# A change to a kernel

A Trainium2 kernel in raw Bass. Each change is traced through the code before it is run; then its result is given, and at the end why.

## The inputs

From the reference program:

~~~python
kernel_name = 'mk_gnn_preln_d2_gnn_r32_57a91c'
~~~

The reference program's inputs, by name, type and shape:

~~~text
x: float32 [50000, 128]
src: int32 [50000]
dst: int32 [50000]
edge_attr_4: float32 [50000, 4]
edge_weight: float32 [50000]
L0_gnn_ln1_g: float32 [128]
L0_gnn_ln1_b: float32 [128]
L0_gnn_Wq: float32 [128, 128]
L0_gnn_bq: float32 [128]
L0_gnn_Wk: float32 [128, 128]
L0_gnn_bk: float32 [128]
L0_gnn_Wv: float32 [128, 128]
L0_gnn_bv: float32 [128]
L0_gnn_We: float32 [128, 4]
L0_gnn_Wskip: float32 [128, 128]
L0_gnn_bskip: float32 [128]
L0_gnn_Wbeta: float32 [1, 384]
L0_gnn_ln2_g: float32 [128]
L0_gnn_ln2_b: float32 [128]
L0_gnn_W1: float32 [512, 128]
L0_gnn_b1: float32 [512]
L0_gnn_W2: float32 [128, 512]
L0_gnn_b2: float32 [128]
L1_gnn_W1_w: float32 [128, 128]
L1_gnn_W1_b: float32 [128]
~~~

## The kernel

This version passes the check below. Parts that the changes do not touch are left out, as marked.

~~~python
from contextlib import ExitStack, contextmanager
import numpy as np
import concourse.bass as bass
from concourse import mybir
F32 = mybir.dt.float32
I32 = mybir.dt.int32
U16 = mybir.dt.uint16
BF16 = mybir.dt.bfloat16
ALU = mybir.AluOpType
ACT = mybir.ActivationFunctionType
AX = mybir.AxisListType
P = 128
D = 128
H = 4
# ... lines 15 to 17 left out
G = 8
GR = G * P
# ... lines 20 to 26 left out
EPS = 1e-5
# ... lines 28 to 30 left out
def at_least(eng, sem, value):
    if isinstance(value, int) and value <= 0:
        return
    eng.wait_ge(sem, value)
def hold(eng, sem):
    eng.sem_inc(sem, 1)
def pipeline(eng, n, depth, half, ways=2, between=()):
    between = dict(between)
    def at(g):
        return (g, g % ways, g // ways) if 0 <= g < n else None
    start, end = -(-(depth - 1) // ways) + 1, (n - 1) // ways
    assert end > start and all(step < ways * start for step in between)
    for step in range(ways * start):
        if step in between:
            between[step]()
        half(*[at(step - d) for d in range(depth)])
    with eng.Fori(start, end) as i:
        for odd in range(ways):
            half(*[(ways * i + (odd - d), (odd - d) % ways, i + (odd - d) // ways) for d in range(depth)])
    for step in range(ways * end, n + depth - 1):
        half(*[at(step - d) for d in range(depth)])
def in_full(n, half, ways=2):
# ... lines 53 to 65 left out
def build(nc, x, src, dst, ea, ln1g, ln1b, wq, bq, wk, bk, wv, bv, we, wskip, bskip, wbeta,
          ln2g, ln2b, w1, b1, w2, b2, wl, bl, out):
    N, E = x.shape[0], src.shape[0]
    NGN = -(-N // GR)
# ... lines 70 to 75 left out
    assert NGN == NGE
    assert N >= 3 * GR and NGE >= 4 and E % 16 == 0 and N < 65536 and TE <= 512 and HI <= 512
    def first_row(g):
        return N - GR if isinstance(g, int) and g == NGN - 1 else g * GR
# ... lines 80 to 96 left out
    with ExitStack() as top:
        def sb(name, shape, dt=F32, ctx=top):
            return ctx.enter_context(nc.sbuf_tensor(name, shape, dt))
        def sem(name, ctx=top):
            return ctx.enter_context(nc.semaphore(name))
        @contextmanager
        def phase():
# ... lines 104 to 107 left out
            with ExitStack() as ctx:
                yield ctx, lambda name, shape, dt=F32: sb(name, shape, dt, ctx), sem_of_phase
            nc.clear_and_free_semaphores(made)
            nc.all_engine_barrier()
        held = sem("held")
        ident = sb("ident", [P, P])
        tri = sb("tri", [P, P])
        ones = sb("ones", [P, P])
        src_col = sb("src_col", [P, TE], I32)
        dst_col = sb("dst_col", [P, TE], I32)
# ... lines 118 to 124 stand in the diff
        wkv_t = sb("wkv_t", [P, D + DV])
        wsk_t = sb("wsk_t", [P, D + 1])
        w1_t = sb("w1_t", [P, FF])
        w2_t = sb("w2_t", [P, 4, D])
        wl_t = sb("wl_t", [P, D])
        wea = sb("wea", [P, G, D + DV])
        bq_row = sb("bq_row", [P, D])
        b2_row = sb("b2_row", [3, D])
        bkv = sb("bkv", [P, 2, D])
        we_sb = sb("we_sb", [ED, D])
        b1_col = sb("b1_col", [P, 4])
        ones3 = sb("ones3", [3, P], BF16)
        b2_parts = sb("b2_parts", [3, 4 * D], BF16)
        bl_row = sb("bl_row", [P, D])
        wa_row = sb("wa_row", [P, D])
        half_neg = sb("half_neg", [P, 512])
        headmap = sb("headmap", [H2, D])
        fix_at = sb("fix_at", [RB, NB], I32)
        through = sb("through", [P, TE])
        node_row = sb("node_row", [P, NGN, G], I32)
        dinv = sb("dinv", [P, NGN, G])
        with phase() as (ctx, t, s):
# ... lines 147 to 185 left out
            thr_set, rows_set = s("thr_set"), s("rows_set")
            ea_copied, we_t, colsum_t = s("ea_copied"), s("we_t"), s("colsum_t")
            loads = [(raw[:, n, :], w) for n, w in enumerate((wq, wk, wv, wskip))]
            loads += [(raw[:, 4:8, :], w1.rearrange("(c p) k -> p c k", p=P)), (raw[:, 8, :], wl), (raw2[:], w2), (rawe[:], we)]
            loads += [(gcol[:, n:n + 1], v.unsqueeze(1)) for n, v in enumerate((ln1g, ln2g))]
            loads += [(bcol[:, n:n + 1], v.unsqueeze(1)) for n, v in enumerate((ln1b, ln2b))]
            loads += [(b1raw[:, n:n + 1], b1[n * P:(n + 1) * P].unsqueeze(1)) for n in range(4)]
            loads += [(brow[:, n, :], v.unsqueeze(0).broadcast_to([P, D])) for n, v in enumerate((bq, bk, bv, bskip, b2, bl))]
            loads += [(wb[:].rearrange("p a b -> p (a b)"), wbeta.broadcast_to([P, 3 * D]))]
# ... lines 195 to 210 stand in the diff
                    if load:
                        g, slot, use = load
                        at_least(sp, h_ready, 2 * (g - WAYS + 1))
                        hold(sp, held)
                        rows = x[bass.ds(first_row(g), GR), :].rearrange("(p t) d -> p t d", t=G)
                        sp.dma_start(x_sb[:, slot], rows).then_inc(x_in[slot], 16)
                        if isinstance(g, int):
                            for to, of in loads[4 * g:4 * g + 4]:
                                sp.dma_start(to, of).then_inc(weights_in, 16)
                    if old:
                        g, slot, use = old
                        if isinstance(g, int) and g == NGN - 1:
                            sp.wait_ge(z_out[(g - 1) % 2], 16 * ((g - 1) // 2 + 1))
                        sp.wait_ge(za_ready, g + 1)
                        hold(sp, held)
                        sp.wait_ge(zd_ready, g + 1)
                        hold(sp, held)
                        rows = z_table[bass.ds(first_row(g), GR), :].rearrange("(p t) d -> p t d", t=G)
                        sp.dma_start(rows, z_sb[:, slot % 2]).then_inc(z_out[slot % 2], 16)
                pipeline(sp, NGN, 5, lambda load, a, b, c, old: half(load, old), WAYS)
                for n in range(2):
# ... lines 232 to 317 stand in the diff
                def _(sp):
                    nodes_a_sync(sp)
                    sp.wait_ge(rows_set, 3)
                    for table, rows in ((dst16, d16), (pen_f, pf), (pen_b, pb)):
                        sp.dma_start(table.rearrange("(b r e) -> r b e", b=NB, r=RB), rows[:]).then_inc(rows_out, 16)
                    sp.wait_ge(thr_set, 1)
                    for b in range(NB):
                        sp.dma_start(through_d[b * RB:(b + 1) * RB].unsqueeze(1), thr[:, b:b + 1]).then_inc(thr_out, 16)
                    sp.wait_ge(thr_out, 16 * NB)
# ... lines 327 to 346 left out
                def _(pool):
# ... lines 348 to 352 left out
                    chain.mark(g.memset(half_neg[:], -0.5))
# ... lines 354 to 489 left out
        with phase() as (ctx, t, s):
# ... lines 491 to 529 left out
            with block:
# ... lines 531 to 543 left out
                def _(sp):
                    def half(ahead, new, old):
                        if ahead:
# ... lines 547 to 549 left out
                            rows = z_table[bass.ds(first_row(g), GR), :].rearrange("(p t) d -> p t d", t=G)
                            sp.dma_start(zn[:, slot], rows).then_inc(zn_in[slot], 16)
                        if new:
# ... lines 553 to 555 left out
                            sp.dma_start(dst_sb[:, slot], dst16[bass.ds(g * GR, GR)].unsqueeze(0).broadcast_to([P, GR])).then_inc(dst_in[slot], 16)
                            at_least(sp, scanned, 3 * (g - 1))
                            hold(sp, held)
                            for to, of in ((penf_sb, pen_f), (penb_sb, pen_b)):
                                rows = of[bass.ds(g * GR, GR)].rearrange("(t e) -> t e", t=G).unsqueeze(1).broadcast_to([G, H, P])
                                sp.dma_start(to[:, slot], rows).then_inc(pen_in[slot], 16)
                        if old:
# ... lines 563 to 565 left out
                            rows = rows0[bass.ds(g * GR, GR), :].rearrange("(t p) c -> p t c", p=P)
                            sp.dma_start(rows, rows_sb[:, slot]).then_inc(stored[slot], 16)
# ... lines 568 to 571 left out
                            rows = skip_table[bass.ds(first_row(g), GR), :].rearrange("(p t) d -> p t d", t=G)
                            sp.dma_start(rows, skip_sb[:, slot]).then_inc(skip_out[slot], 16)
# ... lines 574 to 684 left out
                def _(act):
# ... lines 686 to 694 left out
                    def copy_nodes(g, slot, use, n):
                        act.wait_ge(node_turned, 4 * g + n + 1)
                        at_least(act, node_skipped, 4 * g + n - 1)
                        a.activation(zn_t[:, n % 2].rearrange("p a b -> p (a b)"), p_tr[1][:, 0:2 * P], ACT.Copy, bias=1.0).then_inc(node_copied, 1)
# ... lines 699 to 706 left out
                    def half(new, old):
# ... lines 708 to 712 left out
                        if old:
# ... lines 714 to 716 left out
                            a.activation(weight[:], below[:], ACT.Exp, scale=SCALE).then_inc(weighted, 1)
# ... lines 718 to 752 left out
                def _(dve):
# ... lines 754 to 796 left out
                    def half(new, old):
                        if new:
                            g, slot, use = new
                            at_least(dve, ea_turned, g - 1)
                            v.tensor_copy(metag[:, slot, :, 0:META], meta[:, bass.ds(g * G, G)]).then_inc(meta_ready, 1)
                            v.tensor_copy(lohig[:, slot], lohi[:, bass.ds(g * G, G)]).then_inc(meta_ready, 1)
                        if old:
                            scan(*old)
                            dve.wait_ge(meta_ready, 2 * old[0] + 2)
                            compare(*old, 0)
                        for u in range(4):
                            if new:
                                score(*new, u)
                            if old:
                                message(*old, u)
                                if u < 3:
                                    compare(*old, u + 1)
# ... lines 814 to 837 left out
        with phase() as (ctx, t, s):
            ps = lambda name: ctx.enter_context(nc.psum_tensor(name, [P, 512], F32))
            WAYS = 4
            x_sb = t("xb", [P, WAYS, G, D])
            agg = t("agg", [P, WAYS, G, ROW0])
            at_n = t("at_n", [P, WAYS, G], I32)
            norm = t("normb", [P, WAYS, 2, G])
            h_sb, skip_sb = t("hb", [P, WAYS, G, D]), t("skipb", [P, WAYS, G, D + 1])
# ... lines 846 to 886 left out
            def load_table(eng, table, cols):
                eng.dma_start(cols[:, 0:NGN - 1, :], table[0:(NGN - 1) * GR].rearrange("(g p t) -> p g t", p=P, t=G)).then_inc(tables_in, 16)
                eng.dma_start(cols[:, NGN - 1, :], table[N - GR:N].rearrange("(p t) -> p t", t=G)).then_inc(tables_in, 16)
# ... lines 890 to 895 left out
            def tables_sync(sp):
                sp.wait_ge(rows_set, HB)
                for b in range(HB):
                    n = min(P, HI - b * P)
                    for table, rows in ((node_row_d, row_i), (dinv_d, dinv_r)):
                        sp.dma_start(table[b * P * P:(b * P + n) * P].rearrange("(h l) -> h l", l=P), rows[0:n, b, :]).then_inc(tables_out, 16)
# ... lines 902 to 940 left out
            def join_scalar(act):
# ... lines 942 to 945 left out
                a.activation(decay[:], decay[:], ACT.Exp, scale=SCALE).then_inc(act_x, 1)
                a.activation(gain[:], gain[:], ACT.Exp, scale=SCALE).then_inc(act_x, 1)
            def join_scalar_late(act):
                a = nc.scalar
                act.wait_ge(copied, 4)
                a.activation(wf[:], wf[:], ACT.Exp, scale=SCALE).then_inc(act_x, 1)
                a.activation(wb_[:], wb_[:], ACT.Exp, scale=SCALE).then_inc(act_x, 1)
                act.wait_ge(tables_out, 32 * HB)
                load_table(act, dinv_d, dinv)
            def join_vector(dve):
# ... lines 956 to 1010 left out
                for o, rows, w in ((joined, first_r, wf), (part, before_r, wb_)):
                    chain.mark(v.tensor_tensor(o[:, :, D:MSG], rows[:, :, D:MSG], w[:], ALU.mult))
                    for b in range(NB):
                        chain.mark(v.tensor_tensor(o[:, b, 0:D].rearrange("r (h c) -> r h c", h=H), rows[:, b, 0:D].rearrange("r (h c) -> r h c", h=H),
# ... lines 1015 to 1018 left out
            def flow(eng, half, between=()):
                def split(*groups):
                    half(*[(v[0], v[1] % 2, 2 * v[2] + v[1] // 2, v[1], v[2]) if v else None for v in groups])
                pipeline(eng, NGN, 7, split, WAYS, between)
            block = nc.Block()
            with block:
                @block.sync
                def _(sp):
                    def half(load, fetch, prep, gating, mlp, ending, last):
                        if load:
                            g, slot, use, ring, lap = load
                            at_least(sp, S["xxl_ready"], g - WAYS + 1)
                            hold(sp, held)
                            rows = x[bass.ds(first_row(g), GR), :].rearrange("(p t) d -> p t d", t=G)
                            sp.dma_start(x_sb[:, ring], rows).then_inc(x_in[ring], 16)
                            rows = skip_table[bass.ds(first_row(g), GR), :].rearrange("(p t) d -> p t d", t=G)
                            sp.dma_start(skip_sb[:, ring], rows).then_inc(skip_in[ring], 16)
                        if ending:
                            g, slot, use, *_ = ending
                            if isinstance(g, int) and g == NGN - 1:
                                sp.wait_ge(x1_out[1 - slot], 16 * ((g - 1) // 2 + 1))
                            sp.wait_ge(S["y_ready"], 2 * g + 2)
                            hold(sp, held)
                            rows = bass.ds(first_row(g), GR)
                            sp.dma_start(x1_table[rows, :].rearrange("(p t) d -> p t d", t=G), x1_sb[:, slot]).then_inc(x1_out[slot], 16)
                        if last:
                            g, slot, use, *_ = last
                            if isinstance(g, int) and g == NGN - 1:
                                sp.wait_ge(h2_out[1 - slot], 16 * ((g - 1) // 2 + 1))
                            sp.wait_ge(S["h2_ready"], g + 1)
                            hold(sp, held)
                            sp.dma_start(h2_table[bass.ds(first_row(g), GR), :].rearrange("(p t) d -> p t d", t=G), h2_sb[:, slot]).then_inc(h2_out[slot], 16)
                    ends_sync(sp)
                    flow(sp, half, {2: lambda: tables_sync(sp)})
                    for n in range(2):
                        sp.wait_ge(x1_out[n], 16 * ((NGN - n + 1) // 2))
                        sp.wait_ge(h2_out[n], 16 * ((NGN - n + 1) // 2))
                @block.gpsimd
                def _(pool):
                    def index(g, ring, lap):
                        at_least(pool, agg_in[ring], 16 * G * lap)
                        nc.gpsimd.tensor_copy(at_n[:, ring], node_row[:, bass.ds(g, 1), :].rearrange("p a t -> p (a t)")).then_inc(S["at_ready"], 1)
                    def gather(ring, tiles):
                        for k in tiles:
                            pool.indirect_dma_start(out=agg[:, ring, k], out_offset=None, in_=rows0,
                                                    in_offset=bass.IndirectOffsetOnAxis(ap=at_n[:, ring, k:k + 1], axis=0)).then_inc(agg_in[ring], 16)
                    def half(load, fetch, prep, gating, mlp, ending, last):
                        if load:
                            g, slot, use, ring, lap = load
                            index(g, ring, lap)
                        if fetch:
                            g, slot, use, ring, lap = fetch
                            at_least(pool, S["base_ready"], g - WAYS + 1)
                            pool.wait_ge(S["at_ready"], g + 1)
                            hold(pool, held)
                            gather(ring, range(G))
                        if gating:
                            g, slot, use, *_ = gating
                            pool.wait_ge(S["var2"], g + 1)
                            at_least(pool, S["z2_ready"], 2 * (g - 1))
                            at_least(pool, S["z2_more"], g - 1)
                            nc.gpsimd.tensor_tensor(norm2[:, slot, 0], var2[:], half_neg[:, 0:G], ALU.pow).then_inc(S["rstd2"], 1)
                        if ending:
                            g, slot, use, *_ = ending
                            pool.wait_ge(S["var3"], g + 1)
                            at_least(pool, S["h2_ready"], g - 1)
                            nc.gpsimd.tensor_tensor(norm3[:, slot, 0], var3[:], half_neg[:, 0:G], ALU.pow).then_inc(S["rstd3"], 1)
# ... lines 1086 to 1088 left out
                def _(pe):
# ... lines 1090 to 1104 left out
                    def down(g, q):
                        at_least(pe, S["y_ready"], 2 * (g - 1) + q + 1)
                        pe.wait_ge(S["f1_copied"], 8 * g + 4 * q + 4)
                        hold(pe, held)
# ... lines 1109 to 1113 left out
                    def half(load, fetch, prep, gating, mlp, ending, last):
                        if mlp:
                            for q in range(2):
                                turn_z2(mlp[0], mlp[1], q)
                            for q in range(2):
                                up(mlp[0], q)
                            for q in range(2):
                                down(mlp[0], q)
# ... lines 1122 to 1124 left out
                def _(act):
                    a = nc.scalar
                    def h_of(g, slot, use, ring, lap, tiles):
                        if 0 in tiles:
                            act.wait_ge(x_in[ring], 16 * (lap + 1))
                            act.wait_ge(S["tab_ready"], g + 1)
                            at_least(act, S["base_ready"], g - WAYS + 1)
                        for k in tiles:
                            last = a.activation(h_sb[:, ring, k], x_sb[:, ring, k], ACT.Relu, bias=norm[:, ring, 1, k:k + 1], scale=norm[:, ring, 0, k:k + 1])
                        if G - 1 in tiles:
                            last.then_inc(S["h_ready"], 1)
                    def z2_of(g, slot, ring, q):
                        act.wait_ge(S["norm2_ready"], g + 1)
                        at_least(act, S["z2_turned"], 2 * (g - 1) + q + 1)
                        for k in range(4 * q, 4 * q + 4 - q):
                            last = a.activation(z2[:, k], x_l[:, slot, k], ACT.Identity, bias=norm2[:, slot, 1, k:k + 1], scale=norm2[:, slot, 0, k:k + 1])
# ... lines 1141 to 1145 left out
                    def relu(g, q, c):
                        act.wait_ge(S["f1_done"], 8 * g + 4 * q + c + 1)
                        a.activation(act1[:, q, c], p_f1[c][:, :], ACT.Relu, bias=b1_col[:, c:c + 1]).then_inc(S["f1_copied"], 1)
                    def h2_of(g, slot, use, tiles):
# ... lines 1150 to 1152 left out
                        for k in tiles:
                            last_ = a.activation(h2_sb[:, slot, k, 0:D], x1_sb[:, slot, k], ACT.Relu, bias=norm3[:, slot, 3, k:k + 1], scale=norm3[:, slot, 2, k:k + 1])
                        if G - 1 in tiles:
                            a.activation(h2_sb[:, slot, :, D], norm3[:, slot, 4], ACT.Copy).then_inc(S["h2_ready"], 1)
                    def half(load, fetch, prep, gating, mlp, ending, last):
                        if gating:
                            act.wait_ge(S["logit_ready"], gating[0] + 1)
                            a.activation(gate_e[:], logit[:, gating[1]], ACT.Exp, scale=-1.0).then_inc(S["gate_exp"], 1)
                        if mlp:
                            copy_z2(mlp[0], 0)
                            copy_z2(mlp[0], 1)
                        if last:
                            h2_of(last[0], last[1], last[2], range(2))
                        for q in range(2):
                            if mlp:
                                at_least(act, S["f2_done"], 2 * (mlp[0] - 1) + q + 1)
                            for c in range(4):
                                if mlp:
                                    relu(mlp[0], q, c)
                                if last and c % 2 == 1:
                                    h2_of(last[0], last[1], last[2], (2 + 2 * q + c // 2,))
                        if last:
                            h2_of(last[0], last[1], last[2], range(6, G))
                        if fetch:
                            h_of(*fetch, range(G))
                        if gating:
                            z2_of(gating[0], gating[1], gating[3], 0)
                            z2_of(gating[0], gating[1], gating[3], 1)
# ... lines 1181 to 1183 left out
                def _(dve):
                    v = nc.vector
                    def evacuate(g, slot, use, ring, q):
                        if q == 0:
                            at_least(dve, x1_out[slot], 16 * use)
                            at_least(dve, S["h2_ready"], g - 1)
                        dve.wait_ge(S["f2_done"], 2 * g + q + 1)
                        dve.wait_ge(S["xxl_ready"], g + 1)
                        v.tensor_tensor(x1_sb[:, slot, 4 * q:4 * q + 4].rearrange("p a b -> p (a b)"), p_f2[q][:, :],
                                        x_xl[:, ring, 4 * q:4 * q + 4].rearrange("p a b -> p (a b)"), ALU.add).then_inc(S["y_ready"], 1)
                    def half(load, fetch, prep, gating, mlp, ending, last):
# ... lines 1195 to 1201 stand in the diff
                        if gating:
                            g, slot, use, ring, lap = gating
                            dve.wait_ge(S["gate_exp"], g + 1)
                            v.tensor_scalar(gate_1[:], gate_e[:], 1.0, None, ALU.add).then_inc(S["gates"], 1)
                            dve.wait_ge(S["gates"], 3 * g + 1)
                            v.reciprocal(gate[:], gate_1[:]).then_inc(S["gates"], 1)
                            dve.wait_ge(S["gates"], 3 * g + 2)
                            v.tensor_scalar(stay[:], gate[:], -1.0, 1.0, ALU.mult, ALU.add).then_inc(S["gates"], 1)
                            dve.wait_ge(S["gates"], 3 * g + 3)
                            v.tensor_tensor(keep[:], recip[:, slot], stay[:].unsqueeze(2).broadcast_to([P, G, H]), ALU.mult).then_inc(S["keep_ready"], 1)
                            dve.wait_ge(S["keep_ready"], 2 * g + 1)
                            v.tensor_tensor(base[:].rearrange("p t (h c) -> p t h c", h=H), agg[:, ring, :, 0:D].rearrange("p t (h c) -> p t h c", h=H),
                                            keep[:].unsqueeze(3).broadcast_to([P, G, H, C]), ALU.mult).then_inc(S["keep_ready"], 1)
                            dve.wait_ge(S["keep_ready"], 2 * g + 2)
                            dve.wait_ge(S["h_ready"], g + 1)
                            v.tensor_tensor(base[:], base[:], h_sb[:, ring], ALU.add).then_inc(S["base_ready"], 1)
# ... lines 1218 to 1220 left out
                            for k in range(G):
                                last_ = v.scalar_tensor_tensor(x_l[:, slot, k], skip_sb[:, ring, k, 0:D], gate[:, k:k + 1], base[:, k], ALU.mult, ALU.add)
                            last_.then_inc(S["xl_ready"], 1)
                            dve.wait_ge(S["xl_ready"], g + 1)
                            for k in range(G):
                                last_ = v.bn_stats(six2[:, k], x_l[:, slot, k])
                            last_.then_inc(S["bn2"], 1)
                            dve.wait_ge(S["bn2"], 2 * g + 1)
                            hold(dve, held)
                            for k in range(G):
                                last_ = v.bn_aggr(mv2[:, k], six2[:, k])
# ... lines 1232 to 1234 left out
                            v.tensor_scalar(var2[:], mv2[:, :, 1], EPS, None, ALU.add).then_inc(S["var2"], 1)
                        if ending:
                            g, slot, use, ring, lap = ending
                            dve.wait_ge(S["y_ready"], 2 * g + 2)
                            for k in range(G):
                                last_ = v.bn_stats(six3[:, k], x1_sb[:, slot, k])
                            last_.then_inc(S["bn3"], 1)
                        if ending:
                            g, slot, use, ring, lap = ending
                            dve.wait_ge(S["bn3"], 2 * g + 1)
                            hold(dve, held)
                            for k in range(G):
                                last_ = v.bn_aggr(mv3[:, k], six3[:, k])
# ... lines 1248 to 1250 left out
                            v.tensor_scalar(var3[:], mv3[:, :, 1], EPS, None, ALU.add).then_inc(S["var3"], 1)
                        if gating:
                            g, slot, use, ring, lap = gating
                            dve.wait_ge(S["rstd2"], g + 1)
                            v.scalar_tensor_tensor(norm2[:, slot, 1], mv2[:, :, 0], -1.0, norm2[:, slot, 0], ALU.mult, ALU.mult).then_inc(S["norm2_ready"], 1)
                            v.tensor_tensor(x_xl[:, ring], x_l[:, slot], x_sb[:, ring], ALU.add).then_inc(S["xxl_ready"], 1)
# ... lines 1257 to 1259 left out
                        if prep:
                            g, slot, use, ring, lap = prep
                            dve.wait_ge(agg_in[ring], 16 * G * (lap + 1))
                            v.tensor_scalar(den[:], agg[:, ring, :, DV:MSG], 1e-16, None, ALU.add).then_inc(S["recips"], 1)
# ... lines 1264 to 1266 left out
                            v.tensor_tensor(wa_prod[:], agg[:, ring, :, D:DV], recip[:, slot], ALU.mult).then_inc(S["wa_ready"], 1)
# ... lines 1268 to 1270 left out
                            dve.wait_ge(skip_in[ring], 16 * (lap + 1))
                            at_least(dve, S["gate_exp"], g - 1)
                            v.tensor_tensor(logit[:, slot], skip_sb[:, ring, :, D], wa_sum[:], ALU.add).then_inc(S["logit_ready"], 1)
                        if ending:
# ... lines 1275 to 1278 left out
                            v.tensor_copy(norm3[:, slot, 4], dinv[:, bass.ds(g, 1)].rearrange("p a t -> p (a t)")).then_inc(S["norm3s"], 1)
                            dve.wait_ge(S["norm3s"], 2 * g + 2)
                            v.tensor_copy(stats2[:, bass.ds(g, 1)].rearrange("p a b c -> p (a b) c"), norm3[:, slot, 0:2])
                            v.tensor_tensor(norm3[:, slot, 2:4], norm3[:, slot, 0:2], norm3[:, slot, 4].unsqueeze(1).broadcast_to([P, 2, G]), ALU.mult).then_inc(S["norm3_ready"], 1)
                        if mlp:
                            g, slot, use, ring, lap = mlp
                            evacuate(g, slot, use, ring, 0)
                    flow(dve, half, {2: lambda: join_vector(dve)})
        with phase() as (ctx, t, s):
# ... lines 1288 to 1296 left out
            with block:
                @block.gpsimd
                def _(pool):
                    def gather(g, slot, use):
                        for u in range(4):
                            at_least(pool, summed, 4 * g + u - 7)
                            hold(pool, held)
                            for k in (2 * u, 2 * u + 1):
                                pool.indirect_dma_start(out=h2s[:, slot, k], out_offset=None, in_=h2_table,
                                                        in_offset=bass.IndirectOffsetOnAxis(ap=src_col[:, g * G + k:g * G + k + 1], axis=0)
# ... lines 1307 to 1309 left out
                def _(sp):
                    def half(new, old):
                        if new:
                            g, slot, use = new
                            at_least(sp, same_ready, 4 * (g - 1))
                            hold(sp, held)
                            sp.dma_start(dst_sb[:, slot], dst16[bass.ds(g * GR, GR)].unsqueeze(0).broadcast_to([P, GR])).then_inc(dst_in[slot], 16)
                        if old:
                            g, slot, use = old
                            sp.wait_ge(sums_copied, 4 * g + 4)
                            hold(sp, held)
                            sp.dma_start(rows1[bass.ds(g * GR, GR), :].rearrange("(t p) c -> p t c", p=P), rows_sb[:, slot]).then_inc(stored[slot], 16)
                    pipeline(sp, NGE, 2, half)
# ... lines 1323 to 1325 left out
                def _(dve):
                    def half(new):
                        g, slot, use = new
                        nc.vector.tensor_copy(dst_g[:, slot], meta[:, bass.ds(g * G, G), META - 1]).then_inc(dst_ready, 1)
                        dve.wait_ge(dst_ready, g + 1)
                        dve.wait_ge(dst_in[slot], 16 * (use + 1))
                        for u in range(4):
                            at_least(dve, summed, 4 * g + u - 7)
                            for k in (2 * u, 2 * u + 1):
                                last = nc.vector.tensor_scalar(same[:, slot, k], dst_sb[:, slot, k * P:(k + 1) * P], dst_g[:, slot, k:k + 1], None, ALU.is_equal)
                            last.then_inc(same_ready, 1)
                    pipeline(dve, NGE, 1, half)
                @block.tensor
                def _(pe):
                    def half(new):
                        g, slot, use = new
                        for u in range(4):
                            pe.wait_ge(same_ready, 4 * g + u + 1)
                            pe.wait_ge(gathered[slot][u], 32 * (use + 1))
                            at_least(pe, sums_copied, 4 * g + u - 3)
                            for j in range(2):
                                last = nc.tensor.matmul(p_sum[u][:, j * ROW1:(j + 1) * ROW1], same[:, slot, 2 * u + j], h2s[:, slot, 2 * u + j], start=True, stop=True)
                            last.then_inc(summed, 1)
                    pipeline(pe, NGE, 1, half)
                @block.scalar
                def _(act):
                    def half(new):
                        g, slot, use = new
                        at_least(act, stored[slot], 16 * use)
                        for u in range(4):
                            act.wait_ge(summed, 4 * g + u + 1)
                            nc.scalar.activation(rows_sb[:, slot, 2 * u:2 * u + 2], p_sum[u][:, 0:2 * ROW1].rearrange("p (t c) -> p t c", t=2), ACT.Copy).then_inc(sums_copied, 1)
                    pipeline(act, NGE, 1, half)
# ... lines 1359 to 1409 left out
        with phase() as (ctx, t, s):
            WAYS = 4
            x1_sb, agg = t("x1c", [P, WAYS, G, D]), t("aggc", [P, WAYS, G, ROW1])
            norm, dinv_g = t("normc", [P, WAYS, 2, G]), t("dinv_g", [P, WAYS, G])
# ... lines 1414 to 1425 left out
            with block:
                @block.sync
                def _(sp):
                    def half(new, old):
                        if new:
                            g, slot, use = new
                            at_least(sp, S["out_ready"], g - WAYS + 1)
                            hold(sp, held)
                            sp.dma_start(x1_sb[:, slot], x1_table[bass.ds(first_row(g), GR), :].rearrange("(p t) d -> p t d", t=G)).then_inc(x1_in[slot], 16)
                        if old:
                            g, slot, use = old
                            if isinstance(g, int) and g == NGN - 1:
                                sp.wait_ge(out_out[(g - 1) % 2], 16 * ((g - 1) // 2 + 1))
                            sp.wait_ge(S["out_ready"], g + 1)
                            hold(sp, held)
                            sp.dma_start(out[bass.ds(first_row(g), GR), :].rearrange("(p t) d -> p t d", t=G), out_sb[:, slot % 2]).then_inc(out_out[slot % 2], 16)
                    pipeline(sp, NGN, WAYS + 1, lambda new, a, b, c, old: half(new, old), WAYS)
                    for n in range(2):
                        sp.wait_ge(out_out[n], 16 * ((NGN - n + 1) // 2))
                @block.gpsimd
                def _(pool):
                    def gather(g, slot, use):
# ... lines 1448 to 1450 left out
                        for k in range(G):
                            pool.indirect_dma_start(out=agg[:, slot, k], out_offset=None, in_=rows1,
                                                    in_offset=bass.IndirectOffsetOnAxis(ap=node_row[:, g, k:k + 1], axis=0)).then_inc(agg_in[slot], 16)
                    in_full(NGN, gather, WAYS)
                @block.scalar
                def _(act):
                    a = nc.scalar
                    def half(ahead, new):
                        if ahead:
                            g, slot, use = ahead
                            act.wait_ge(S["tab_ready"], 2 * g + 2)
                            act.wait_ge(x1_in[slot], 16 * (use + 1))
                            at_least(act, S["hb_ready"], g - 1)
                            at_least(act, S["mixed_ready"], g - 1)
                            for k in range(G):
                                last = a.activation(h2[:, slot % 2, k], x1_sb[:, slot, k], ACT.Relu, bias=norm[:, slot, 1, k:k + 1], scale=norm[:, slot, 0, k:k + 1])
                            last.then_inc(S["h2_ready"], 1)
                        if new:
                            g, slot, use = new
                            for q in range(2):
                                act.wait_ge(S["turned"], 2 * g + q + 1)
                                at_least(act, S["multiplied"], 2 * (g - 1) + q + 1)
                                a.activation(m_t[:, q].rearrange("p a b -> p (a b)"), p_mt[q][:, :], ACT.Copy).then_inc(S["copied"], 1)
# ... lines 1474 to 1477 left out
                    def half(new):
                        g, slot, use = new
                        pe.wait_ge(S["mixed_ready"], g + 1)
                        for q in range(2):
                            at_least(pe, S["copied"], 2 * (g - 1) + q + 1)
                            for k in range(4):
                                last = t_.transpose(p_mt[q][:, k * P:(k + 1) * P], mixed[:, 4 * q + k], ident[:])
                            last.then_inc(S["turned"], 1)
                        for q in range(2):
                            pe.wait_ge(S["copied"], 2 * g + q + 1)
                            at_least(pe, S["total_ready"], 2 * (g - 1) + q + 1)
                            for k in range(4):
                                last = t_.matmul(p_w[q][:, k * D:(k + 1) * D], m_t[:, q, k], wl_t[:], start=True, stop=True)
                            last.then_inc(S["multiplied"], 1)
                    pipeline(pe, NGN, 1, half, WAYS)
                @block.vector
                def _(dve):
                    v = nc.vector
                    def half(ahead, new, old):
                        if ahead:
# ... lines 1498 to 1500 left out
                            v.tensor_copy(norm[:, slot], stats2[:, bass.ds(g, 1)].rearrange("p a b c -> p (a b) c")).then_inc(S["tab_ready"], 1)
                            v.tensor_copy(dinv_g[:, slot], dinv[:, bass.ds(g, 1)].rearrange("p a t -> p (a t)")).then_inc(S["tab_ready"], 1)
# ... lines 1503 to 1545 left out
~~~

## The check

Each version is built for the chip and then run in the instruction-level simulator with its race detector on. The run must end, and the outputs must be finite and agree with the reference within bounds. A version can fail by a data race, a semaphore race, a deadlock, NaN or inf, wrong values, a read of memory that it has not written, or a refusal by the build. The simulator fills memory that was never written with NaN and refuses most reads of bytes that still belong to an earlier tile. The race detector takes semaphore waits and drains, with what follows from them, as order. Queue order serves between TensorE's matmuls and transposes, except in the row-tile case below; on another engine it does not order a compute instruction's write after an earlier compute instruction's read, whatever the distance. It also counts as data races, when nothing orders them, two engines on one PSUM bank and 32-partition quadrant, reads included; two matmuls from different row tiles of one tiling mode into one bank and quadrant; and two Pool instructions in which different Q7 cores both read or both write the same 16 partitions, the cores being counted from each operand's start partition. A wait on an engine's compute instruction covers its earlier compute instructions. Most reads of SBUF or PSUM bytes last written under another tensor's name are refused, padding included.

## Change 1, to the kernel above

~~~diff
--- before.py
+++ after.py
@@ -118,7 +118,7 @@
         lohi = sb("lohi", [P, TE, 2])
         meta = sb("meta", [P, TE, META])
         iota16 = sb("iota16", [P, 512], U16)
-        stats = sb("stats", [P, NGN, 4, G])
+        stats = sb("stats", [P, NGN, 2, G])
         stats2 = sb("stats2", [P, NGN, 2, G])
         deg = sb("deg", [P, HI])
         wq_t = sb("wq_t", [P, D])
@@ -195,16 +195,16 @@
             LOADS = 16 * len(loads)
             assert len(loads) <= 4 * 8
             WAYS, ZA = 4, 7
-            x_sb, h_sb, z_sb = t("xa", [P, WAYS, G, D]), t("ha", [P, 2, G, D]), t("za", [P, 2, G, D])
+            x_sb, h_sb, z_sb = t("xa", [P, WAYS, G, D]), t("ha", [P, WAYS, G, D]), t("za", [P, 2, G, D])
             six = t("six", [P, 2, 2, G, 6])
             mv = t("mva", [P, 2, 2, G, 2])
-            var = t("vara", [P, 2, 2, G])
-            norm = t("norma", [P, 4, 4, G])
-            minus = t("minus", [P, 4, G])
+            spread, var = t("spread", [P, G]), t("vara", [P, 2, G])
+            norm = t("norma", [P, WAYS, 2, G])
+            minus = t("minus", [P, WAYS, G])
             x_in, z_out = [s(f"xa_in{n}") for n in range(WAYS)], [s(f"za_out{n}") for n in range(2)]
-            bn_done, aggr_done, var_ready, rstd_ready, norm_ready = (
-                [s(f"a_{name}{n}") for n in range(2)] for name in ("bn_done", "aggr_done", "var_ready", "rstd_ready", "norm_ready"))
-            minus_ready = s("a_minus_ready")
+            bn_done, aggr_done, rstd_ready, eps_added = (
+                [s(f"a_{name}{n}") for n in range(2)] for name in ("bn_done", "aggr_done", "rstd_ready", "eps_added"))
+            minus_ready, var_ready, norm_ready = s("a_minus_ready"), s("a_var_ready"), s("a_norm_ready")
             h_ready, za_ready, zd_ready, stats_kept = s("a_h_ready"), s("a_za_ready"), s("a_zd_ready"), s("a_stats_kept")
             def nodes_a_sync(sp):
                 def half(load, old):
@@ -232,86 +232,104 @@
                     sp.wait_ge(z_out[n], 16 * ((NGN - n + 1) // 2))
             def nodes_a_vector(dve):
                 v = nc.vector
-                def moments(g, slot, which, rows, ready):
-                    par = slot % 2
+                def begin(g, slot, which, rows, ready):
                     for k in range(G):
                         ready(k)
-                        last = v.bn_stats(six[:, which, par, k], rows[:, k])
+                        last = v.bn_stats(six[:, which, slot % 2, k], rows[:, k])
                     last.then_inc(bn_done[which], 1)
+                def finish(g, slot, which):
                     dve.wait_ge(bn_done[which], g + 1)
                     hold(dve, held)
                     for k in range(G):
-                        last = v.bn_aggr(mv[:, which, par, k], six[:, which, par, k])
+                        last = v.bn_aggr(mv[:, which, slot % 2, k], six[:, which, slot % 2, k])
                     last.then_inc(aggr_done[which], 1)
                     dve.wait_ge(aggr_done[which], g + 1)
-                    at_least(dve, rstd_ready[which], g - 1)
-                    if which == 0:
-                        v.tensor_scalar(minus[:, slot], mv[:, 0, par, :, 0], -1.0, None, ALU.mult).then_inc(minus_ready, 1)
-                        v.tensor_scalar(var[:, 0, par], mv[:, 0, par, :, 1], EPS, None, ALU.add).then_inc(var_ready[0], 1)
-                    else:
-                        v.scalar_tensor_tensor(var[:, 1, par], var[:, 0, par], EPS, mv[:, 1, par, :, 1], ALU.mult, ALU.add).then_inc(var_ready[1], 1)
-                def offset(g, slot, which):
-                    dve.wait_ge(rstd_ready[which], g + 1)
-                    v.scalar_tensor_tensor(norm[:, slot, 2 * which + 1], mv[:, which, slot % 2, :, 0], -1.0,
-                                           norm[:, slot, 2 * which], ALU.mult, ALU.mult).then_inc(norm_ready[which], 1)
-                def half(new, mid, old):
+                def half(new, mid, late, old):
                     if new:
                         g, slot, use = new
                         dve.wait_ge(x_in[slot], 16 * (use + 1))
-                        moments(g, slot, 0, x_sb[:, slot], lambda k: None)
+                        begin(g, slot, 0, x_sb[:, slot], lambda k: None)
+                    if late:
+                        g, slot, use = late
+                        at_least(dve, norm_ready, g - 1)
+                        finish(g, slot, 1)
+                        at_least(dve, eps_added[1], g - 1)
+                        v.scalar_tensor_tensor(var[:, slot % 2], mv[:, 0, slot % 2, :, 1], EPS, mv[:, 1, slot % 2, :, 1],
+                                               ALU.mult, ALU.add).then_inc(var_ready, 1)
+                    if new:
+                        g, slot, use = new
+                        at_least(dve, eps_added[0], g - 1)
+                        at_least(dve, var_ready, g - 1)
+                        hold(dve, held)
+                        finish(g, slot, 0)
+                        at_least(dve, stats_kept, g - WAYS + 1)
+                        v.tensor_scalar(minus[:, slot], mv[:, 0, slot % 2, :, 0], -1.0, None, ALU.mult).then_inc(minus_ready, 1)
                     if old:
                         g, slot, use = old
-                        offset(g, slot, 1)
-                        dve.wait_ge(norm_ready[1], g + 1)
+                        dve.wait_ge(rstd_ready[1], g + 1)
+                        v.scalar_tensor_tensor(norm[:, slot, 1], mv[:, 1, slot % 2, :, 0], -1.0, norm[:, slot, 0],
+                                               ALU.mult, ALU.mult).then_inc(norm_ready, 1)
+                        dve.wait_ge(norm_ready, g + 1)
                         at_least(dve, z_out[slot % 2], 16 * (2 * use + slot // 2))
                         for k in range(ZA, G):
-                            last = v.tensor_scalar(z_sb[:, slot % 2, k], h_sb[:, slot % 2, k], norm[:, slot, 2, k:k + 1],
-                                                   norm[:, slot, 3, k:k + 1], ALU.mult, ALU.add)
+                            last = v.tensor_scalar(z_sb[:, slot % 2, k], h_sb[:, slot, k], norm[:, slot, 0, k:k + 1],
+                                                   norm[:, slot, 1, k:k + 1], ALU.mult, ALU.add)
                         last.then_inc(zd_ready, 1)
-                        v.tensor_copy(stats[:, bass.ds(g, 1)].rearrange("p a b c -> p (a b) c"), norm[:, slot]).then_inc(stats_kept, 1)
                     if mid:
                         g, slot, use = mid
-                        moments(g, slot, 1, h_sb[:, slot % 2], lambda k: dve.wait_ge(h_ready, 2 * g + k // 4 + 1) if k % 4 == 0 else None)
-                        offset(g, slot, 0)
-                pipeline(dve, NGN, 3, half, WAYS)
+                        begin(g, slot, 1, h_sb[:, slot], lambda k: dve.wait_ge(h_ready, 2 * g + k // 4 + 1) if k % 4 == 0 else None)
+                pipeline(dve, NGN, 4, half, WAYS)
             def nodes_a_gpsimd(pool):
-                def power(g, slot, which):
-                    pool.wait_ge(var_ready[which], g + 1)
-                    at_least(pool, stats_kept, g - 3)
-                    nc.gpsimd.tensor_tensor(norm[:, slot, 2 * which], var[:, which, slot % 2], half_neg[:, 0:G], ALU.pow).then_inc(rstd_ready[which], 1)
-                def half(new, mid):
+                def half(new, late):
                     if new:
-                        power(new[0], new[1], 0)
-                        if isinstance(new[0], int) and new[0] == 3:
+                        g, slot, use = new
+                        kept = stats[:, bass.ds(g, 1)].rearrange("p a b c -> p (a b) c")
+                        pool.wait_ge(aggr_done[0], g + 1)
+                        hold(pool, held)
+                        nc.gpsimd.tensor_scalar(spread[:], mv[:, 0, slot % 2, :, 1], EPS, None, ALU.add).then_inc(eps_added[0], 1)
+                        pool.wait_ge(eps_added[0], g + 1)
+                        nc.gpsimd.tensor_tensor(kept[:, 0], spread[:], half_neg[:, 0:G], ALU.pow).then_inc(rstd_ready[0], 1)
+                        pool.wait_ge(rstd_ready[0], g + 1)
+                        pool.wait_ge(minus_ready, g + 1)
+                        nc.gpsimd.tensor_tensor(kept[:, 1], kept[:, 0], minus[:, slot], ALU.mult).then_inc(stats_kept, 1)
+                        if isinstance(g, int) and g == 3:
                             pool.wait_ge(padded, 11 * 16)
                             for b in range(NB):
                                 window = bass.AP(dst_pad.tensor, b * RB * P, [[P, RB], [1, P + 2]])
                                 pool.dma_start(dstw[:, b, :], window).then_inc(edges_in, 16)
                             pool.dma_start(srcw[:], src_pad.rearrange("(b r e) -> r b e", b=NB, r=RB)).then_inc(edges_in, 16)
                             pool.dma_start(eaw[:], ea_pad.rearrange("(b r e) j -> r b (e j)", b=NB, r=RB)).then_inc(edges_in, 16)
-                    if mid:
-                        power(mid[0], mid[1], 1)
-                pipeline(pool, NGN, 2, half, WAYS)
+                    if late:
+                        g, slot, use = late
+                        pool.wait_ge(var_ready, g + 1)
+                        at_least(pool, rstd_ready[1], g)
+                        hold(pool, held)
+                        nc.gpsimd.tensor_scalar(var[:, slot % 2], var[:, slot % 2], EPS * EPS, None, ALU.add).then_inc(eps_added[1], 1)
+                        pool.wait_ge(eps_added[1], g + 1)
+                        at_least(pool, za_ready, g - WAYS + 1)
+                        at_least(pool, zd_ready, g - WAYS + 1)
+                        nc.gpsimd.tensor_tensor(norm[:, slot, 0], var[:, slot % 2], half_neg[:, 0:G], ALU.pow).then_inc(rstd_ready[1], 1)
+                pipeline(pool, NGN, 3, lambda new, mid, late: half(new, late), WAYS)
             def nodes_a_scalar(act):
-                def half(mid, old):
-                    if mid:
-                        g, slot, use = mid
+                def half(new, old):
+                    if new:
+                        g, slot, use = new
                         act.wait_ge(minus_ready, g + 1)
-                        at_least(act, zd_ready, g - 1)
-                        at_least(act, za_ready, g - 1)
+                        at_least(act, zd_ready, g - WAYS + 1)
+                        at_least(act, za_ready, g - WAYS + 1)
                         for k in range(G):
-                            last = nc.scalar.activation(h_sb[:, slot % 2, k], x_sb[:, slot, k], ACT.Relu, bias=minus[:, slot, k:k + 1])
+                            last = nc.scalar.activation(h_sb[:, slot, k], x_sb[:, slot, k], ACT.Relu, bias=minus[:, slot, k:k + 1])
                             if k % 4 == 3:
                                 last.then_inc(h_ready, 1)
                     if old:
                         g, slot, use = old
-                        act.wait_ge(norm_ready[1], g + 1)
+                        act.wait_ge(norm_ready, g + 1)
                         at_least(act, z_out[slot % 2], 16 * (2 * use + slot // 2))
                         for k in range(ZA):
-                            last = nc.scalar.activation(z_sb[:, slot % 2, k], h_sb[:, slot % 2, k], ACT.Identity, bias=norm[:, slot, 3, k:k + 1],
-                                                        scale=norm[:, slot, 2, k:k + 1])
+                            last = nc.scalar.activation(z_sb[:, slot % 2, k], h_sb[:, slot, k], ACT.Identity, bias=norm[:, slot, 1, k:k + 1],
+                                                        scale=norm[:, slot, 0, k:k + 1])
                         last.then_inc(za_ready, 1)
-                pipeline(act, NGN, 2, half, WAYS)
+                pipeline(act, NGN, 4, lambda new, mid, late, old: half(new, old), WAYS)
             block = nc.Block()
             with block:
                 @block.sync
@@ -1195,7 +1213,7 @@
                         if fetch:
                             g, slot, use, ring, lap = fetch
                             at_least(dve, S["h_ready"], g - WAYS + 1)
-                            v.tensor_copy(norm[:, ring], stats[:, bass.ds(g, 1), 0:2].rearrange("p a b c -> p (a b) c")).then_inc(S["tab_ready"], 1)
+                            v.tensor_copy(norm[:, ring], stats[:, bass.ds(g, 1)].rearrange("p a b c -> p (a b) c")).then_inc(S["tab_ready"], 1)
                         if ending:
                             g, slot, use, ring, lap = ending
                             evacuate(g, slot, use, ring, 1)
~~~

### Trace

1. Hunks in order.
 - `stats` goes from `[P, NGN, 4, G]` to `[P, NGN, 2, G]`.
 - `h_sb` goes from 2 to `WAYS` slots. `spread` `[P, G]` is new, `var` loses its `which` axis, and `norm` becomes `[P, WAYS, 2, G]`. `eps_added[0..1]` are new; `var_ready` and `norm_ready` become single semaphores.
 - `nodes_a_vector` becomes a four-stage pipeline (new, mid, late, old) with `begin` and `finish` split.
 - `nodes_a_gpsimd` computes both EPS additions, both powers, and writes `stats` directly.
 - `nodes_a_scalar` writes h at `new` and z three steps later.
 - The later phase copies all of `stats[:, bass.ds(g, 1)]` into `norm[:, ring]`.

2. Arithmetic. Previously the first variance was `var0 + EPS` and the second `(var0 + EPS) * EPS + var1`. Now VectorE writes `var0 * EPS + var1`, and Pool adds `EPS * EPS`. These are the same value. The kept offset was `-mean * rstd`; now it is `kept[:, 0] * minus`, with `minus = -mean`. The z scale and offset move from rows 2, 3 to rows 0, 1 of `norm`, and all z readers follow (`norm[:, slot, 0, ...]`, `norm[:, slot, 1, ...]`). The values agree.

3. Shape of the later read. `stats[:, bass.ds(g, 1)]` rearranged is `[P, 2, G]`, and the target `norm[:, ring]` of that phase is `[P, 2, G]`. Pool's `kept[:, 0]` is `[P, G]`, matching `spread[:]` and `half_neg[:, 0:G]`. These match.

4. `six` and `mv[0]`. At VectorE step s, new = s, mid = s-1, late = s-2, old = s-3. `begin(s, 0)` rewrites `six[0, s%2]`, last read by `bn_aggr` of s-2, whose `aggr_done[0] >= s-1` VectorE already waited on. `mv[0, s%2]` is rewritten in `finish(s, 0)`. Its readers for s-2 are three: Pool's `spread` add, VectorE's `minus`, and late's `scalar_tensor_tensor`. `eps_added[0] >= s-1` covers the first. `var_ready >= s-1` covers the third, and with it the earlier `minus` on the same engine. At s=5 both waits are for 4, meaning groups 0 to 3, and late has just issued group 3. All three readers are ordered.

5. `mv[1]` and `six[1]`. `finish(g, 1)` runs at step g+2 after `at_least(dve, norm_ready, g - 1)`, which covers group g-2's offset read (old at step g+1) and the older var read before it. `begin(g, 1)` at step g+1 rewrites `six[1]`, read by `finish(g-2, 1)` at step g, where `aggr_done[1]` was waited on. Is `finish` reading finished statistics? `dve.wait_ge(bn_done[which], g + 1)` answers that.

6. `var`. Could VectorE overwrite `var[g%2]` while Pool's pow of g-2 still reads it? `eps_added[1] >= g-1` alone covers only the in-place add, not the pow. However, `norm_ready >= g-1` implies the offset of g-2 completed, and that instruction followed `dve.wait_ge(rstd_ready[1], g + 1)` with g-2 in place of g. For g=6: `rstd_ready[1] >= 5` was waited on for group 4 at step 7, and `var` for 6 is written at step 8. The missing cover is supplied by the old stage's wait.

7. Pool's own chain. `spread` for g is rewritten after `rstd_ready[0] >= g`, waited on in the prior turn, so pow g-1 has read it. The add is waited on by `eps_added[0] >= g+1`, pow by `rstd_ready[0] >= g+1`, and `minus` by `minus_ready >= g+1`. In the late part, the in-place add has `var_ready >= g+1` ahead of it, and pow waits on `eps_added[1] >= g+1`. The Trainium skill warns that consecutive Pool instructions are no barrier between cores; each dependence here has its wait, and every operand starts at partition 0, so cores keep their own partitions. No Pool operand is in PSUM.

8. `minus` and `norm` slots, four apart. `minus[slot]` for g replaces g-4. Pool's reader is covered by `stats_kept >= g-3`. ScalarE's h of g-4 is covered because `begin(g-4, 1)` at step g-3 waited on `h_ready` up to `2*(g-4)+2`. `norm[slot, 0]` is written by Pool after `za_ready >= g-3` and `zd_ready >= g-3`. `norm[slot, 1]` is written by VectorE after `rstd_ready[1] >= g+1`, which Pool posted after those same two waits, so the order carries over.

9. `h_sb` and `x_sb`. h for g overwrites g-4 after `zd_ready >= g-3` and `za_ready >= g-3`; VectorE's `bn_stats` reads of g-4 come before its z of g-4 in the queue, so the `zd_ready` wait covers them. ScalarE's z reads its own h: `norm_ready >= g+1` comes after VectorE waited on `h_ready`, so h is complete. The load into `x_sb` waits on `h_ready >= 2*(g-3)`, and h followed `minus_ready`, hence the `bn_stats` of that group too.

10. `z_sb`. Group g is use `2*use + slot//2` of half `slot%2`. For g=6: slot 2, use 1, value 16*3; groups 0, 2, 4 are stored. Correct. Tiles 0 to 6 come from ScalarE and 7 from VectorE, and the store waits on both `za_ready` and `zd_ready`.

11. Deadlock, step s.
 - VectorE's late s-2 needs its own earlier posts and Pool's eps of s-4, from Pool step s-2.
 - `finish(s, 0)` needs Pool's eps of s-2; `minus` needs `stats_kept` of s-4.
 - Old s-3 needs Pool's late s-3, at Pool step s-1, which needs `aggr_done` and `minus` of s-1 and `var_ready` of s-3, all from VectorE step s-1, plus z of s-7.
 - Mid s-1 needs h of s-1, from ScalarE step s-1, which needs z of s-5 and, in ScalarE's queue, `norm_ready` of s-5 from VectorE step s-2.
 - The load of s needs h of s-4; the store of s-5 before it needs z from VectorE step s-2, whose x was loaded at sync step s-2.
 
 Every arrow goes back. In the first trips `at_least` drops non-positive integers. The rolled part starts at step 8 for depths 3, 4 and 5 alike, so `g == 3` still occurs once, in the unrolled lead-in. The last trips drain late and old without new, which post nothing that new would need.

12. Semaphores. Each of `eps_added`, `rstd_ready`, `stats_kept` is raised only by Pool; `minus_ready`, `var_ready`, `norm_ready` only by VectorE. The count is 8+3 against 10+1, so no growth. Before phase end, VectorE's wait on the last `rstd_ready[1]` covers Pool's earlier `stats` writes, so the later reader has them.

13. Space. `h_sb` adds 8 KiB per partition; `stats` gives back 64 bytes per group, `norm` 256. The phase's other buffers are left out, so the total cannot be formed. `tensor_scalar` with an immediate on Pool reads and writes fp32 in SBUF; the printed lines show nothing against it.

14. Weighing. No fault was found. The riskiest new access is VectorE's rewrite of `var[:, slot % 2]` while Pool's pow may read it; `dve.wait_ge(rstd_ready[1], g + 1)` in the old stage closes it. The remaining doubt is space in this phase and the unseen lines. The forecast is that the version should pass.

Verdict before the run: it passes the check (chance of passing: 88 in 100).

### Result

The version passed the check. It also gave the right result on a Trainium2 chip.

## Why change 1 passed

A near version failed with a data race:

~~~text
RaceCondition: Single-core race (core 0)
WRITE(mva) without proper synchronization with prior op READ(mva) which is DVE instruction #63, but this WRITE is only synchronized with DVE instructions through #62.
Prior Instruction I-946 : DVE TensorScalarPtr wait:S[a_aggr_done1]>=1 out=[dt.float32@vara_set:[[16, 128], [1, 8]]] in=[dt.float32@mva_set+1:[[64, 128], [2, 8]], 0.00001, dt.float32@mva_set+33:[[64, 128], [2, 8]]] op0=AluOpType.mult reverse0=False op1=AluOpType.add reverse1=False apply_transpose=False is_tensor_scalar_addr=False is_scalar_tensor_tensor=True is_tensor_tensor_scan=False negate_second_output=False  update:S[a_var_ready]++1
[cut]
~~~

From that version to this one:

~~~diff
--- before.py
+++ after.py
@@ -252,4 +252,5 @@
                     if late:
                         g, slot, use = late
+                        at_least(dve, norm_ready, g - 1)
                         finish(g, slot, 1)
                         at_least(dve, eps_added[1], g - 1)
@@ -259,4 +260,6 @@
                         g, slot, use = new
                         at_least(dve, eps_added[0], g - 1)
+                        at_least(dve, var_ready, g - 1)
+                        hold(dve, held)
                         finish(g, slot, 0)
                         at_least(dve, stats_kept, g - WAYS + 1)
~~~

The tightest place is `mv[:, 0, slot % 2]` in VectorE's new stage. At step 2, late is group 0 and issues the `scalar_tensor_tensor` that reads `mv[:, 0, 0, :, 1]`. In the same step `finish(2, 0)` writes `mv` at `which` 0, parity 0, the same bytes. Nothing but queue order stands between them, unless `at_least(dve, var_ready, g - 1)` does: for g = 2 it waits for 1, the increment of exactly that read. In general `g - 1` is the post of late group g-2.

The near version lacks that wait. Its message names a READ by a DVE instruction with inputs `mva_set+1` and `mva_set+33`, waiting for `a_aggr_done1` at 1 and raising `a_var_ready`: group 0's variance. The later WRITE is synchronized only through #62, one short of #63. The cut message does not name the writer; it is likely the `bn_aggr` of `finish(2, 0)`. The wait on `eps_added[0]` covers only Pool's read.

The deciding rule is the check's: outside TensorE, queue order does not order a compute instruction's write after an earlier compute instruction's read. Whether the missing wait would harm a chip was not run.

The trace in hindsight. The forecast was right. Step 4 decided it: it listed late's `scalar_tensor_tensor` among the readers of `mv[0]`, matched it to `var_ready >= s-1`, and recounted at s=5 as groups 0 to 3. Step 14 ranked the `var` rewrite as riskiest, while the near run broke on `mva`, which step 4 had already closed. The pass settles step 13's doubt about space and the legality of Pool's `tensor_scalar`, and the unseen lines that step 14 left open.

To carry over. When a two-slot buffer's write is moved next to a later pipeline stage on the same VectorE queue, list every reader of that slot two groups back, the same engine's own included. Match each one to a completed wait.
